# Ordering of the layer-1 raw weight loads on the SP queue against the end of the layer-0 routing phase

A Trainium2 kernel in raw Bass, reviewed for correctness before it was run.

## The reference

~~~python
import numpy as np
import jax
import jax.numpy as jnp
def _softmax(x, axis=-1):
    return jax.nn.softmax(x, axis=axis)
def _gelu(x):
    return jax.nn.gelu(x, approximate=True)
def _silu(x):
    return jax.nn.silu(x)
def _sigmoid(x):
    return jax.nn.sigmoid(x)
def _layernorm(x, axis=-1, eps=1e-05):
    m = jnp.mean(x, axis=axis, keepdims=True)
    v = jnp.var(x, axis=axis, keepdims=True)
    return (x - m) / jnp.sqrt(v + eps)
def _scatter_add(tgt, idx, src, axis=0):
    return tgt.at[idx].add(src)
def _segment_sum(src, seg, n):
    return jax.ops.segment_sum(src, seg, n)
kernel_name = 'mk_seq_postln_d2_jaxref_r8_7d7fbb'
def setup_inputs(seed: int=0):
    np.random.seed(seed)
    _w = jnp.asarray
    def _L0_attn_setup():
        import jax, jax.numpy as jnp
        import numpy as np
        N_HEADS = 16
        N_KV_HEADS = 4
        MAX_TIMESCALE = 10000.0
        def rms_norm(x):
            var = jnp.mean(jnp.square(x.astype(jnp.float32)), axis=-1, keepdims=True)
            return (x * jax.lax.rsqrt(var + 1e-06)).astype(x.dtype)
        def rotate_half(x):
            x1, x2 = jnp.split(x, 2, axis=-1)
            return jnp.concatenate([-x2, x1], axis=-1)
        def sine_table(features, length):
            fraction = jnp.arange(0, features, 2, dtype=jnp.float32) / features
            inv_freq = 1.0 / MAX_TIMESCALE ** fraction
            sinusoid = jnp.arange(length, dtype=jnp.float32)[:, None] * inv_freq[None, :]
            sinusoid = jnp.concatenate([sinusoid, sinusoid], axis=-1)
            return (jnp.sin(sinusoid), jnp.cos(sinusoid))
        key = jax.random.key(seed)
        ks = jax.random.split(key, 5)
        B, T, C = (2, 128, 256)
        N, K = (N_HEADS, N_KV_HEADS)
        H = C // N
        init_std = np.sqrt(2.0 / (5.0 * C))
        wang_std = 2.0 / 24 / np.sqrt(N * H)
        x = jax.random.normal(ks[0], (B, T, C), dtype=jnp.float32)
        q_kernel = jax.random.normal(ks[1], (C, N * H), dtype=jnp.float32) * init_std
        k_kernel = jax.random.normal(ks[2], (C, K * H), dtype=jnp.float32) * init_std
        v_kernel = jax.random.normal(ks[3], (C, K * H), dtype=jnp.float32) * init_std
        out_kernel = jax.random.normal(ks[4], (N * H, C), dtype=jnp.float32) * wang_std
        return {'x': x, 'q_kernel': q_kernel, 'k_kernel': k_kernel, 'v_kernel': v_kernel, 'out_kernel': out_kernel}
    _L0_attn_in = _L0_attn_setup()
    def _L0_ffn_setup():
        import jax, jax.numpy as jnp
        import numpy as np
        E, H, I = (8, 256, 512)
        TOP_K = 1
        B, S = (1, 256)
        key = jax.random.key(seed)
        ks = jax.random.split(key, 7)
        std = 0.02
        return {'hidden_states': jax.random.normal(ks[0], (B, S, H), dtype=jnp.float32), 'router_w': jax.random.normal(ks[1], (E, H), dtype=jnp.float32) * std, 'gate_up_proj': jax.random.normal(ks[2], (E, H, 2 * I), dtype=jnp.float32) * std, 'down_proj': jax.random.normal(ks[3], (E, I, H), dtype=jnp.float32) * std, 'shared_gate_w': jax.random.normal(ks[4], (H, I), dtype=jnp.float32) * std, 'shared_up_w': jax.random.normal(ks[5], (H, I), dtype=jnp.float32) * std, 'shared_down_w': jax.random.normal(ks[6], (I, H), dtype=jnp.float32) * std}
    _L0_ffn_in = _L0_ffn_setup()
    def _L1_attn_setup():
        import jax, jax.numpy as jnp
        import numpy as np
        HIDDEN = 256
        NUM_HEADS = 16
        HEAD_DIM = HIDDEN // NUM_HEADS
        key = jax.random.key(seed)
        ks = jax.random.split(key, 5)
        B, S, H = (2, 256, HIDDEN)
        qkv_bound = float(np.sqrt(6.0 / (H + 3 * H)))
        out_bound = float(np.sqrt(6.0 / (H + H)))
        return {'x': jax.random.normal(ks[0], (B, S, H), dtype=jnp.float32), 'W_qkv': jax.random.uniform(ks[1], (3 * H, H), minval=-qkv_bound, maxval=qkv_bound, dtype=jnp.float32), 'b_qkv': jnp.zeros((3 * H,), dtype=jnp.float32), 'W_out': jax.random.uniform(ks[2], (H, H), minval=-out_bound, maxval=out_bound, dtype=jnp.float32), 'b_out': jnp.zeros((H,), dtype=jnp.float32)}
    _L1_attn_in = _L1_attn_setup()
    def _L1_ffn_setup():
        import jax, jax.numpy as jnp
        import numpy as np
        BLOCK = 64
        def dequant4bit(q, scale):
            return (q.astype(jnp.float32) - 7.5) * jnp.repeat(scale, BLOCK, axis=1)
        key = jax.random.key(seed)
        ks = jax.random.split(key, 11)
        B, S, D, H, R = (4, 256, 256, 1024, 16)
        return {'x1': jax.random.normal(ks[0], (B, S, D), jnp.float32), 'w_up_q': jax.random.randint(ks[1], (H, D), 0, 16, dtype=jnp.int32), 'w_up_scale': jax.random.uniform(ks[2], (H, D // BLOCK), jnp.float32) * 0.02, 'b_up': jax.random.normal(ks[3], (H,), jnp.float32) * 0.01, 'w_up_lora_a': jax.random.normal(ks[4], (D, R), jnp.float32) * 0.02, 'w_up_lora_b': jax.random.normal(ks[5], (R, H), jnp.float32) * 0.02, 'w_down_q': jax.random.randint(ks[6], (D, H), 0, 16, dtype=jnp.int32), 'w_down_scale': jax.random.uniform(ks[7], (D, H // BLOCK), jnp.float32) * 0.02, 'b_down': jax.random.normal(ks[8], (D,), jnp.float32) * 0.01, 'w_down_lora_a': jax.random.normal(ks[9], (H, R), jnp.float32) * 0.02, 'w_down_lora_b': jax.random.normal(ks[10], (R, D), jnp.float32) * 0.02}
    _L1_ffn_in = _L1_ffn_setup()
    _d = {'L0_attn_x': _L0_attn_in['x'], 'L0_attn_q_kernel': _L0_attn_in['q_kernel'], 'L0_attn_k_kernel': _L0_attn_in['k_kernel'], 'L0_attn_v_kernel': _L0_attn_in['v_kernel'], 'L0_attn_out_kernel': _L0_attn_in['out_kernel'], 'L0_ffn_router_w': _L0_ffn_in['router_w'], 'L0_ffn_gate_up_proj': _L0_ffn_in['gate_up_proj'], 'L0_ffn_down_proj': _L0_ffn_in['down_proj'], 'L0_ffn_shared_gate_w': _L0_ffn_in['shared_gate_w'], 'L0_ffn_shared_up_w': _L0_ffn_in['shared_up_w'], 'L0_ffn_shared_down_w': _L0_ffn_in['shared_down_w'], 'L1_attn_W_qkv': _L1_attn_in['W_qkv'], 'L1_attn_b_qkv': _L1_attn_in['b_qkv'], 'L1_attn_W_out': _L1_attn_in['W_out'], 'L1_attn_b_out': _L1_attn_in['b_out'], 'L1_ffn_w_up_q': _L1_ffn_in['w_up_q'], 'L1_ffn_w_up_scale': _L1_ffn_in['w_up_scale'], 'L1_ffn_b_up': _L1_ffn_in['b_up'], 'L1_ffn_w_up_lora_a': _L1_ffn_in['w_up_lora_a'], 'L1_ffn_w_up_lora_b': _L1_ffn_in['w_up_lora_b'], 'L1_ffn_w_down_q': _L1_ffn_in['w_down_q'], 'L1_ffn_w_down_scale': _L1_ffn_in['w_down_scale'], 'L1_ffn_b_down': _L1_ffn_in['b_down'], 'L1_ffn_w_down_lora_a': _L1_ffn_in['w_down_lora_a'], 'L1_ffn_w_down_lora_b': _L1_ffn_in['w_down_lora_b']}
    _x0 = _d['L0_attn_x']
    _d['L0_attn_x'] = jax.random.normal(jax.random.fold_in(jax.random.key(seed), 1), (4, 512, 256), dtype=_x0.dtype)
    del _x0
    return _d
def reference(L0_attn_x, L0_attn_q_kernel, L0_attn_k_kernel, L0_attn_v_kernel, L0_attn_out_kernel, L0_ffn_router_w, L0_ffn_gate_up_proj, L0_ffn_down_proj, L0_ffn_shared_gate_w, L0_ffn_shared_up_w, L0_ffn_shared_down_w, L1_attn_W_qkv, L1_attn_b_qkv, L1_attn_W_out, L1_attn_b_out, L1_ffn_w_up_q, L1_ffn_w_up_scale, L1_ffn_b_up, L1_ffn_w_up_lora_a, L1_ffn_w_up_lora_b, L1_ffn_w_down_q, L1_ffn_w_down_scale, L1_ffn_b_down, L1_ffn_w_down_lora_a, L1_ffn_w_down_lora_b):
    def _L0_attn_ref(x, q_kernel, k_kernel, v_kernel, out_kernel):
        import jax, jax.numpy as jnp
        import numpy as np
        N_HEADS = 16
        N_KV_HEADS = 4
        MAX_TIMESCALE = 10000.0
        def rms_norm(x):
            var = jnp.mean(jnp.square(x.astype(jnp.float32)), axis=-1, keepdims=True)
            return (x * jax.lax.rsqrt(var + 1e-06)).astype(x.dtype)
        def rotate_half(x):
            x1, x2 = jnp.split(x, 2, axis=-1)
            return jnp.concatenate([-x2, x1], axis=-1)
        def sine_table(features, length):
            fraction = jnp.arange(0, features, 2, dtype=jnp.float32) / features
            inv_freq = 1.0 / MAX_TIMESCALE ** fraction
            sinusoid = jnp.arange(length, dtype=jnp.float32)[:, None] * inv_freq[None, :]
            sinusoid = jnp.concatenate([sinusoid, sinusoid], axis=-1)
            return (jnp.sin(sinusoid), jnp.cos(sinusoid))
        B, T, C = x.shape
        N, K = (N_HEADS, N_KV_HEADS)
        G = N // K
        H = C // N
        q = rms_norm(jnp.dot(x, q_kernel))
        k = rms_norm(jnp.dot(x, k_kernel))
        v = jnp.dot(x, v_kernel)
        q = q.reshape(B, T, K, G, H)
        k = k.reshape(B, T, K, H)
        v = v.reshape(B, T, K, H)
        sin, cos = sine_table(H, T)
        qcos = cos[None, :, None, None, :]
        qsin = sin[None, :, None, None, :]
        kcos = cos[None, :, None, :]
        ksin = sin[None, :, None, :]
        q = (q * qcos + rotate_half(q) * qsin).astype(x.dtype)
        k = (k * kcos + rotate_half(k) * ksin).astype(x.dtype)
        scale = jax.lax.rsqrt(jnp.array(H, dtype=jnp.float32)).astype(q.dtype)
        logits = jnp.einsum('btkgh,bskh->bkgts', q * scale, k)
        probs = jax.nn.softmax(logits.astype(jnp.float32), axis=-1).astype(logits.dtype)
        encoded = jnp.einsum('bkgts,bskh->btkgh', probs, v)
        encoded = encoded.reshape(B, T, N * H)
        return jnp.dot(encoded, out_kernel)
    def _L0_ffn_ref(hidden_states, router_w, gate_up_proj, down_proj, shared_gate_w, shared_up_w, shared_down_w):
        import jax, jax.numpy as jnp
        import numpy as np
        E, H, I = (8, 256, 512)
        TOP_K = 1
        B, S = (1, 256)
        orig_shape = hidden_states.shape
        x = hidden_states.reshape(-1, H)
        T = x.shape[0]
        logits = x @ router_w.T
        top_vals, top_idx = jax.lax.top_k(logits, TOP_K)
        scores = jnp.full_like(logits, -jnp.inf)
        scores = scores.at[jnp.arange(T)[:, None], top_idx].set(top_vals)
        scores = jax.nn.sigmoid(scores.astype(jnp.float32)).astype(logits.dtype)
        xr = x[None, :, :] * scores.T[:, :, None]
        gate_up = jnp.einsum('eth,ehf->etf', xr, gate_up_proj)
        gate, up = jnp.split(gate_up, 2, axis=-1)
        routed = jnp.einsum('etf,efh->eth', up * jax.nn.silu(gate), down_proj)
        routed_sum = routed.sum(axis=0)
        shared = jax.nn.silu(x @ shared_gate_w) * (x @ shared_up_w) @ shared_down_w
        return (shared + routed_sum).reshape(orig_shape)
    def _L1_attn_ref(x, W_qkv, b_qkv, W_out, b_out):
        import jax, jax.numpy as jnp
        import numpy as np
        HIDDEN = 256
        NUM_HEADS = 16
        HEAD_DIM = HIDDEN // NUM_HEADS
        B, S, H = x.shape
        qkv = x @ W_qkv.T + b_qkv
        q, k, v = jnp.split(qkv, 3, axis=-1)
        def to_heads(t):
            return t.reshape(B, S, NUM_HEADS, HEAD_DIM).transpose(0, 2, 1, 3)
        q, k, v = (to_heads(q), to_heads(k), to_heads(v))
        scale = HEAD_DIM ** (-0.5)
        scores = jnp.einsum('bnqd,bnkd->bnqk', q, k) * scale
        causal = jnp.triu(jnp.ones((S, S), dtype=bool), k=1)
        scores = jnp.where(causal, -jnp.inf, scores)
        attn = jax.nn.softmax(scores, axis=-1)
        out = jnp.einsum('bnqk,bnkd->bnqd', attn, v)
        out = out.transpose(0, 2, 1, 3).reshape(B, S, H)
        return out @ W_out.T + b_out
    def _L1_ffn_ref(x1, w_up_q, w_up_scale, b_up, w_up_lora_a, w_up_lora_b, w_down_q, w_down_scale, b_down, w_down_lora_a, w_down_lora_b):
        import jax, jax.numpy as jnp
        import numpy as np
        BLOCK = 64
        def dequant4bit(q, scale):
            return (q.astype(jnp.float32) - 7.5) * jnp.repeat(scale, BLOCK, axis=1)
        w_up = dequant4bit(w_up_q, w_up_scale).T
        y1 = x1 @ w_up + b_up + x1 @ w_up_lora_a @ w_up_lora_b
        x2 = jax.nn.relu(y1)
        w_down = dequant4bit(w_down_q, w_down_scale).T
        y2 = x2 @ w_down + b_down + x2 @ w_down_lora_a @ w_down_lora_b
        return y2
    x = L0_attn_x
    x = _layernorm(x + _L0_attn_ref(x, L0_attn_q_kernel, L0_attn_k_kernel, L0_attn_v_kernel, L0_attn_out_kernel), axis=-1)
    x = _layernorm(x + _L0_ffn_ref(x, L0_ffn_router_w, L0_ffn_gate_up_proj, L0_ffn_down_proj, L0_ffn_shared_gate_w, L0_ffn_shared_up_w, L0_ffn_shared_down_w), axis=-1)
    x = _layernorm(x + _L1_attn_ref(x, L1_attn_W_qkv, L1_attn_b_qkv, L1_attn_W_out, L1_attn_b_out), axis=-1)
    x = _layernorm(x + _L1_ffn_ref(x, L1_ffn_w_up_q, L1_ffn_w_up_scale, L1_ffn_b_up, L1_ffn_w_up_lora_a, L1_ffn_w_up_lora_b, L1_ffn_w_down_q, L1_ffn_w_down_scale, L1_ffn_b_down, L1_ffn_w_down_lora_a, L1_ffn_w_down_lora_b), axis=-1)
    return x
_drawn_inputs = setup_inputs
def setup_inputs(seed=0):
    import zlib
    import numpy as np
    out = dict(_drawn_inputs(seed))
    spreads = {'L1_attn_b_qkv': (0.0, 0.1), 'L1_attn_b_out': (0.0, 0.1)}
    factors = {'L0_attn_q_kernel': 8.0,
     'L0_attn_k_kernel': 8.0,
     'L0_attn_v_kernel': 8.0,
     'L0_attn_out_kernel': 8.0,
     'L0_ffn_router_w': 6.694,
     'L0_ffn_gate_up_proj': 6.237,
     'L0_ffn_down_proj': 6.223,
     'L1_ffn_b_up': 7.415,
     'L1_ffn_w_up_lora_a': 2.68,
     'L1_ffn_w_up_lora_b': 2.676,
     'L1_ffn_b_down': 8.0,
     'L1_ffn_w_down_lora_a': 2.767,
     'L1_ffn_w_down_lora_b': 2.77,
     'L0_ffn_shared_gate_w': 8.0,
     'L0_ffn_shared_up_w': 8.0,
     'L0_ffn_shared_down_w': 8.0}
    for name, (base, spread) in spreads.items():
        noise = np.random.default_rng([zlib.crc32(name.encode()), seed]).standard_normal(out[name].shape)
        drawn = base * np.exp(spread * noise) if base else spread * noise
        out[name] = jnp.asarray(drawn.astype(out[name].dtype))
    for name, factor in factors.items():
        out[name] = (out[name] * factor).astype(out[name].dtype)
    return out
~~~

## The kernel before

This version failed with a data race:

~~~text
RaceCondition: Single-core race (core 0)
WRITE(arena) without proper synchronization with prior op READ(arena) which is PE instruction #965, but this WRITE is only synchronized with PE instructions through #964. The current op is SDMA packets on HWDGE queue of SP (qSPDynamicHW) engines 0,1,2,3,4,5,6,7,8,9,10,11,12,13,14,15 (#46 on engine 0).
Prior Instruction I-1853 :  PE Matmult wait:S[unit_free0]>=42 out=[dt.float32@ps_set+2560:[[4096, 128], [1, 23]]] in=[dt.float32@arena_set:[[53200, 23], [1, 23]], dt.float32@arena_set+49240:[[53200, 23], [1, 128]]] start_tensor_calc=True stop_tensor_calc=True is_transpose=True tile_size=(32, 128) tile_position=(0, 0)  update:S[unit_full0]++1
Current Instruction I-107 :  SP DMACopy out=[dt.int32@arena_set+48120:[[53200, 128], [1024, 2], [1, 1024]]] in=[dt.int32@in_w_down_q_set:[[1024, 128], [131072, 2], [1, 1024]]] queue=qSPDynamicHW mode=Copy oob_is_err=True cce_op=AluOpType.bypass single_packet=False ant_dge_precooked=True  update:S[layer1_raw_loaded]+=16
~~~

Parts that the change does not touch are left out, as marked.

~~~python
from contextlib import ExitStack
import numpy as np
import concourse.bass as bass
from concourse import mybir
F32 = mybir.dt.float32
BF16 = mybir.dt.bfloat16
I32 = mybir.dt.int32
U32 = mybir.dt.uint32
ALU = mybir.AluOpType
ACT = mybir.ActivationFunctionType
AX = mybir.AxisListType
P = 128
B = 4
S = 512
C = 256
NC_ = C // P
NT = S // P
TT = B * NT
NH = 16
HD = C // NH
KV0 = 4
QK0 = C + KV0 * HD
QKV0 = C + 2 * KV0 * HD
E = 8
FE = 512
NF = FE // P
MT = TT + E - 1
HID = 1024
NK = HID // P
RANK = 16
BLOCK = 64
HG = NH // 4
Q_PARTS = (0, 0, 0, 1, 1, 2)
K_PARTS = (0, 1, 2, 0, 1, 0)
STACK = 6 * HD
UNITS = 3
LN_EPS = 1e-5
RMS_EPS = 1e-6
NEG = -1e30
MAXES = [(qt, h, 4 // (qt + 1) if qt < 2 else 1) for qt in range(NT)
         for h in range(0, NH, 4 // (qt + 1) if qt < 2 else 1)]
A_START = """X0 X1 Q0 Q1 Q2 Q3 rp0 rp1 +X0 +X1 V0 K0 K1 rp2 T0 T1 +Q0 +Q1 +Q2 +Q3 +rp0 +rp1 +rp2"""
A_FIRST = """.rw0 | | | | | +K0 +K1 | >X0 | +T0 | +T1 | | >X1 | | | | | |"""
A_SECOND = """-F0 -F1 .V0 -G0 -F2 -F3 +Q0 | -G1 -P0 | -P1 +Q1 | +Q2 | +Q3 | +rp0 +rp1 +rp2 | -N0 -N1 | -R0 -Sg0 | -Sg1
-Sg2 -Sg3 | +K0 +K1 -Su0 | +T0 +T1 | -Su1 -Su2 | -Su3 | | -D0 | -D1 |"""
A_THIRD = """-F0 -F1 .V0 +X0 +X1 -G0 | -F2 -F3 +Q0 | -G1 -P0 | -P1 +Q1 | +Q2 | +Q3 +rp0 +rp1 +rp2 | -N0 -N1 | | -Sg0
-Sg1 -R0 -Sg2 -Sg3 | -Su0 | +K0 +K1 | +T0 +T1 -Su1 | -Su2 | -Su3 | -D0 | -D1 |"""
A_LAST = """.V0 -F0 -F1 | -G0 -F2 | | -F3 | -G1 -P0 -P1 | | -N0 | -N1 | -R0 -Sg0 | -Sg1 -Sg2 | -Sg3 | -Su0 -Su1 |
-Su2 | -Su3 | -D0 | -D1 |"""
A_END = """-F0 -F1 -G0 -F2 -F3 -G1 -P0 -P1 -N0 -N1 -R0 RK0 -Sg0 -Sg1 -Sg2 -Sg3 -Su0 -Su1 -Su2 -Su3 -D0 -D1 ID0 Wq0
Wq1 Wq2 Wo0"""
C_START = """Wb0 Wat0 Wat1 Wat2 Wu0 Wul0 Wu1 Wul1 Wu2 Wul2 Wu3 Wul3 cL0 Wd0 Wd1 cX0 cL1 Wd2 Wd3 cX1 cQ0 cQ1 cK0 cQ2
cK1 cQ3 cK2 cV0 cK3 cV1 Wdl0 Wdl1 +cL0 Wdl2 +cX0 +cL1 Wdl3 +cX1 m +cQ0 m +cK0 m m +cQ1 m m m m +cK1 m m
+cQ2 m m m +cK2 m m +cQ3 m m m m +cK3 m m m m m m m m m m m m m m m m m m m m +cV0 m m m m m cM0 +cV1"""
C_FIRST = """+m | | +m +m | +m | +m +m | +m +m +m +m | +m +m +m | +m +m +m +m +m | +m +m +m +m | +m +m +m | +m +m | +m
+m +m +m +m | +m +m +m | +m +m +m +m +m +m +m +m +m | +cM0 >cL0 | >cL1 |"""
C_SECOND = """-cF0 -cF1 +cX0 | -cG0 -cF2 -cF3 +cX1 +cQ0 | -cG1 +cK0 -cP0 +cQ1 | -cP1 +cK1 +cQ2 | +cQ3 +cK2 =cO0 +cK3 |
# ... lines 58 to 60 left out
C_THIRD = """-cF0 -cF1 +cX0 | -cG0 -cF2 -cF3 +cX1 +cQ0 | -cG1 +cK0 -cP0 +cQ1 | -cP1 +cK1 +cQ2 | +cQ3 +cK2 =cO0 +cK3 |
# ... lines 62 to 64 left out
C_LAST = """-cF0 -cF1 | -cG0 -cF2 | -cF3 -cG1 -cP0 | -cP1 =cO0 | =cO1 -cN0 -cN1 | -cH0 -cH1 | -cH2 | -cH3 | -cH4 |
-cH5 | | -cH6 | -cH7 | -cD0 | -cD1 -cO0 | -cD2 -cD3 |"""
C_END = """-cF0 -cF1 -cG0 -cF2 -cF3 -cP0 -cG1 -cP1 -cN0 -cI0 -cI1 -cI2 -cI3 -cI4 -cN1 -cI5 -cI6 -cI7 =cO1 -cI8 -cI9
-cI10 -cI11 -cD0 -cI12 -cI13 -cD1 -cI14 -cI15 -cO0 -cD2 -cD3 -cO1"""
DVE_ONLY = ("rp", "V", "cK", "cL", "cO")
# ... lines 70 to 106 left out
def post_ln_layers(nc, ins, out):
# ... lines 108 to 110 left out
    with ExitStack() as ctx:
        words = (nc.sbuf_bytes_remaining() if callable(nc.sbuf_bytes_remaining) else nc.sbuf_bytes_remaining) // 32 * 8 - 8
        arena = ctx.enter_context(nc.sbuf_tensor("arena", [P, words], F32))
        ps = ctx.enter_context(nc.psum_tensor("ps", [P, 8, 512], F32))
# ... lines 115 to 206 left out
        cmp = place([24, E])
        ej = place([24])
        ej_i = place([24], I32)
        xg = place([2, C])
        xg_t = place([2, NC_, P])
        sg = place([2, FE])
        hh = place([2, FE])
        hh_t = place([2, NF, P])
        yg = place([2, C])
        assert top[0] <= zone_end, (top[0], zone_end)
        top[0] = zone_end
        w1_qkv = place([NC_, 3 * C])
        w1_o = place([NC_, C])
        w_up = place([NC_, HID])
        w_dn = place([NK, C])
        b_qk = place([4])
        b_up = place([NK])
        raw_at = top[0]
        n_qkv = place([6, C])
        n_o = place([2, C])
        n_up = place([NK, C])
        n_ups = place([NK, C // BLOCK])
        n_dn = place([2, HID])
        n_dns = place([2, HID // BLOCK])
        n_ua = place([2, RANK])
        n_ub = place([HID])
        n_da = place([NK, RANK])
        n_db = place([C])
        ua_t = place([C])
        da_t = place([HID])
        raw_end = top[0]
        assert top[0] <= small_at, (top[0], small_at)
        n_b = onehot.rearrange("p t e -> p (t e)")
        top[0] = gu_at
        cq_stack = place([2, NH, S], BF16)
        ck_stack = place([2, NH, S], BF16)
        assert top[0] <= dn_at
        top[0] = dn_at
        cv_aug = place([2, NT, NH, 2 * HD])
        hid_t = place([NK, S])
        assert top[0] <= after_dn
        top[0] = zone
        bv_b = place([C])
        bo_b = place([C])
        bd_b = place([C])
        yrow = place([NT, C])
        c_x_t = place([NC_, S])
        c_a_t = place([NC_, S])
        c_x3_t = place([NC_, S])
        y2 = place([NT, C])
        mneg = place([NT, NH])
        mparts = place([NT, 2, NH], BF16)
        m_t = place([S], BF16)
        cattn = place([2, C])
        cresid = place([S])
        qf = [place([S])]
        assert top[0] <= zone_end, (top[0], zone_end)
        top[0] = raw_at
        cparts = place([2, 3, S], BF16)
        cprobs = place([2, 4, S])
        co_sb = place([HG, S])
        qf += [place([S])]
        assert top[0] <= raw_end
        top[0] = end_a
        scr = nc.dram_tensor("parts_dram", [B, 3, 2 * C, S], BF16).ap()
        xs_dram = nc.dram_tensor("xs_dram", [TT * P, C], F32).ap()
        id_dram = nc.dram_tensor("id_dram", [MT * P, 1], F32).ap()
        yg_dram = nc.dram_tensor("yg_dram", [MT * P, C], F32).ap()
        def sem(name):
            return ctx.enter_context(nc.semaphore(name))
        s_ident = sem("identity_loaded")
        s_const = sem("rope_tables_and_triangle_loaded")
        s_small = sem("small_operands_loaded")
        s_x = [sem(f"x_loaded{b}") for b in range(B)]
        s_w0 = sem("attn_weights_loaded")
        s_w1 = sem("shared_weights_loaded")
        s_gu = sem("gate_up_loaded")
        s_dn = sem("down_loaded")
        s_zero = sem("slots_zeroed")
        s_zrow = sem("zero_row_ready")
        s_xs = sem("xs_in_dram")
        s_idr = sem("ids_loaded")
        s_ones = sem("ones_ready")
        unit_full = [sem(f"unit_full{i}") for i in range(UNITS)]
        unit_free = [sem(f"unit_free{i}") for i in range(UNITS)]
        rope_done = sem("rope_done")
        v_ready = sem("v_ready")
        s_full = [sem(f"scores_full{i}") for i in range(2)]
        exp_done = [sem(f"exp_done{i}") for i in range(2)]
        masked = sem("probs_masked")
        pv_done = sem("pv_done")
        o_evac = sem("o_evacuated")
        x1_ready = sem("x1_ready")
        silu_done = sem("silu_done")
        topped = sem("top_ready")
        exp_sc = sem("score_exp_ready")
        xs_ready = sem("xs_ready")
        dve = sem("dve_chain")
        poolc = sem("pool_chain")
        slots_ready = sem("slots_ready")
        experts_ready = sem("experts_ready")
        s_scat = sem("rows_scattered")
        xg_in = [sem(f"xg_loaded{i}") for i in range(2)]
        xgt_ps = sem("xg_transposed")
        xgt_sb = sem("xgT_ready")
        g_full = sem("gate_full")
        u_full = sem("up_full")
        sg_ready = sem("gate_silu_ready")
        h_done = sem("h_ready")
        ht_ps = sem("h_transposed")
        ht_sb = sem("hT_ready")
        y_full = sem("expert_out_full")
        y_sb = sem("expert_out_ready")
        y_st = [sem(f"expert_out_stored{i}") for i in range(2)]
        s_proj = sem("layer1_projections_loaded")
        s_nat = sem("layer1_raw_loaded")
        s_bias = sem("layer1_bias_loaded")
        deq = sem("dequantised")
        bqk_ready = sem("qk_bias_ready")
        gathered = sem("rows_gathered")
        x2_ready = sem("x2_ready")
        cparts_ready = sem("cparts_ready")
        cs_scr = [sem(f"cparts_in_dram{i}") for i in range(2)]
        cs_stack = [sem(f"cstacks_loaded{i}") for i in range(2)]
        m_parts = sem("max_parts_ready")
        s_m = sem("max_rows_loaded")
        kones = sem("k_ones_ready")
        x3_ready = sem("x3_ready")
        y_ready = sem("y_ready")
        s_out = sem("out_stored")
        def qk_columns(i):
            return slice(C, QK0) if i == 0 else slice(P * (i - 1), P * i)
        def qk_width(i):
            return KV0 * HD if i == 0 else P
        def bank(step):
            return ps[:, 8 - UNITS + unit_no[step] % UNITS, :]
        def take(pe, step):
            u = unit_no[step]
            if u >= UNITS:
                pe.wait_ge(unit_free[u % UNITS], u // UNITS)
            return ps[:, 8 - UNITS + u % UNITS, :]
        def filled(eng, step):
            u = unit_no[step]
            eng.wait_ge(unit_full[u % UNITS], u // UNITS + 1)
            return ps[:, 8 - UNITS + u % UNITS, :]
        def consumed(eng, step):
            u = unit_no[step]
            eng.wait_ge(unit_free[u % UNITS], u // UNITS + 1)
        def full_of(step):
            return unit_full[unit_no[step] % UNITS]
        def free_of(step):
            return unit_free[unit_no[step] % UNITS]
        block = ctx.enter_context(nc.Block())
        head0, headc = NT * HG, NT * HG
        @block.sync
        def _(sp):
            x_rows = ins["x"].rearrange("b (t p) c -> b p t c", p=P)
            sp.dma_start(ident, ins["ident"]).then_inc(s_ident, 16)
            sp.dma_start(x_sb[:, 0:NT, :], x_rows[0]).then_inc(s_x[0], 16)
            sp.dma_start(w_qkv[:, :, 0:C], ins["q_kernel"].rearrange("(c p) n -> p c n", p=P)).then_inc(s_w0, 16)
            sp.dma_start(w_qkv[:, :, C:QK0], ins["k_kernel"].rearrange("(c p) n -> p c n", p=P)).then_inc(s_w0, 16)
            sp.dma_start(w_qkv[:, :, QK0:QKV0], ins["v_kernel"].rearrange("(c p) n -> p c n", p=P)).then_inc(s_w0, 16)
            for dst, name in ((cosb, "cos"), (sinb, "sin"), (upper, "upper"), (kmask, "kmask")):
                sp.dma_start(dst, ins[name]).then_inc(s_const, 16)
            for dst, src in ((w_o, ins["out_kernel"].rearrange("(c p) n -> p c n", p=P)), (tok_id, ins["tok_id"]),
                             (n_rw[0:E], ins["router_w"]), (iotae, ins["iotae"]), (iotaj, ins["iotaj"])):
                sp.dma_start(dst, src).then_inc(s_small, 16)
            for b in range(1, B):
                sp.dma_start(x_sb[:, NT * b:NT * b + NT, :], x_rows[b]).then_inc(s_x[b], 16)
            sp.dma_start(s_gate, ins["shared_gate_w"].rearrange("(c p) n -> p c n", p=P)).then_inc(s_w1, 16)
            sp.dma_start(s_up, ins["shared_up_w"].rearrange("(c p) n -> p c n", p=P)).then_inc(s_w1, 16)
            sp.dma_start(s_down, ins["shared_down_w"].rearrange("(c p) n -> p c n", p=P)).then_inc(s_w1, 16)
            def stack(step, dst, order, row, nh, s_done):
                for j in range(6):
                    sp.dma_start(dst[HD * j:HD * (j + 1), 0:nh, :],
                                 scr[step, order[j], row:row + nh * HD, :].rearrange("(h d) n -> d h n", d=HD))\
                      .then_inc(s_done, 16)
            def gate_up_load(experts):
                for e in experts:
                    sp.dma_start(gu[:, e, :, :], ins["gate_up_proj"][e].rearrange("(c p) n -> p c n", p=P))\
                      .then_inc(s_gu, 16)
            def xs_store(b):
                sp.wait_ge(xs_ready, b + 1)
                sp.dma_start(xs_dram[S * b:S * (b + 1), :].rearrange("(t p) c -> p t c", p=P), xs).then_inc(s_xs, 16)
            sp.wait_ge(s_zrow, 1)
            sp.dma_start(id_dram.rearrange("(j p) a -> j (p a)", p=P), id_row[0:MT, :]).then_inc(s_zero, 16)
            gate_up_load(range(E - 1))
            for b in range(B - 1):
                xs_store(b)
            sp.wait_ge(pv_done, head0 * B)
            gate_up_load((7,))
            for e in range(E):
                sp.dma_start(dn[:, e, :, :], ins["down_proj"][e].rearrange("(f p) n -> p f n", p=P)).then_inc(s_dn, 16)
            xs_store(3)
            sp.wait_ge(s_scat, 16 * TT)
            sp.dma_start(id_row[0:MT, :], id_dram.rearrange("(j p) a -> j (p a)", p=P)).then_inc(s_idr, 16)
            consumed(sp, ("D", B - 1, 0))
            consumed(sp, ("D", B - 1, 1))
            sp.dma_start(n_qkv, ins["W_qkv"].rearrange("(r p) n -> p r n", p=P)).then_inc(s_proj, 16)
            sp.dma_start(n_o, ins["W_out"].rearrange("(r p) n -> p r n", p=P)).then_inc(s_proj, 16)
            for dst, src in ((n_up.bitcast(I32), ins["w_up_q"].rearrange("(r p) n -> p r n", p=P)),
                             (n_ups, ins["w_up_scale"].rearrange("(r p) n -> p r n", p=P)),
                             (n_dn.bitcast(I32), ins["w_down_q"].rearrange("(r p) n -> p r n", p=P)),
                             (n_dns, ins["w_down_scale"].rearrange("(r p) n -> p r n", p=P)),
                             (n_ua, ins["w_up_lora_a"].rearrange("(r p) n -> p r n", p=P)),
                             (n_ub[0:RANK], ins["w_up_lora_b"]),
                             (n_da, ins["w_down_lora_a"].rearrange("(r p) n -> p r n", p=P)),
                             (n_db[0:RANK], ins["w_down_lora_b"]),
                             (n_b[0:4], ins["b_qkv"][0:2 * C].rearrange("(r p) -> r p", p=P)),
                             (n_b[4:4 + NK], ins["b_up"].rearrange("(r p) -> r p", p=P))):
                sp.dma_start(dst, src).then_inc(s_nat, 16)
            def y_store(j, half):
                sp.wait_ge(y_sb, j + 1)
                sp.dma_start(yg_dram[bass.ds(j * P, P), :], yg[:, half, :]).then_inc(y_st[half], 16)
            y_store(0, 0)
            with sp.Fori(0, 10) as i:
                for d in (1, 2):
                    y_store(2 * i + d, d % 2)
            y_store(21, 1)
            y_store(22, 0)
            sp.wait_ge(y_full, MT)
            for dst, src in ((bv_b, ins["b_qkv"][2 * C:3 * C]), (bo_b, ins["b_out"]), (bd_b, ins["b_down"])):
                sp.dma_start(dst, src.rearrange("(a n) -> a n", a=1).to_broadcast([P, C])).then_inc(s_bias, 16)
            for step in c_steps:
                n, b, i = step
                if n == "cK":
                    sp.wait_ge(cparts_ready, 4 * b + i + 1)
                    sp.dma_start(scr[b, :, P * i:P * (i + 1), :].rearrange("r p n -> p r n"), cparts[:, i % 2, :, :])\
                      .then_inc(cs_scr[i % 2], 16)
                    if i == 3:
                        sp.wait_ge(cs_scr[0], 32 * (b + 1))
                        sp.wait_ge(cs_scr[1], 32 * (b + 1))
                        if b >= 2:
                            sp.wait_ge(pv_done, head0 * B + headc * (b - 1))
                        stack(b, cq_stack[:, b % 2], Q_PARTS, 0, NH, cs_stack[b % 2])
                        stack(b, ck_stack[:, b % 2], K_PARTS, C, NH, cs_stack[b % 2])
                elif n == "cM":
                    consumed(sp, step)
                    for j in range(2):
                        sp.dma_start(cq_stack[STACK + j:STACK + j + 1, b % 2, :, :], m_t[NH * j:NH * (j + 1), :])\
                          .then_inc(s_m, 16)
                elif n == "cO":
                    sp.wait_ge(y_ready, 2 * b + i + 1)
                    sp.dma_start(out.rearrange("b (t p) c -> b p t c", p=P)[b][:, 2 * i:2 * i + 2, :],
                                 y2[:, 2 * i:2 * i + 2, :]).then_inc(s_out, 16)
            sp.wait_ge(s_out, 32 * B)
        @block.tensor
        def _(pe):
            def transposes(step, pieces):
                dst = take(pe, step)
                for col, src, idn, rows in pieces:
                    n = src.shape[0]
                    last = nc.tensor.transpose(dst[0:rows, col:col + n], src, idn)
                last.then_inc(full_of(step), 1)
            def products(step, groups):
                dst = take(pe, step)
                for (rows, lo, hi), pairs in groups:
                    for n, (a, w) in enumerate(pairs):
                        last = nc.tensor.matmul(dst[0:rows, lo:hi], a, w, start=(n == 0), stop=(n == len(pairs) - 1))
                last.then_inc(full_of(step), 1)
            def cols(t):
                return slice(P * t, P * (t + 1))
            pe.wait_ge(s_ident, 16)
            for step in a_steps:
                n, b, i = step
                if n == "rw":
                    pe.wait_ge(s_small, 80)
                    transposes(step, [(E * c, n_rw[0:E, cols(c)], ident[0:E, 0:E], P) for c in range(2)])
                elif n == "X":
                    pe.wait_ge(s_x[b], 16)
                    transposes(step, [(P * (2 * t + c), x_sb[:, NT * b + 2 * i + t, cols(c)], ident, P)
                                for t in range(2) for c in range(2)])
                elif n == "Q":
                    consumed(pe, ("X", b, 0))
                    consumed(pe, ("X", b, 1))
                    pe.wait_ge(s_w0, 48)
                    products(step, [((P, 0, QKV0), [(x_t[:, c, cols(i)], w_qkv[:, c, :]) for c in range(2)])])
                elif n == "K":
                    pe.wait_ge(rope_done, 3 * b + 1)
                    transposes(step, [(P * t, k_rep[:, t, cols(i)], ident, P) for t in range(NT)])
                elif n == "T":
                    pe.wait_ge(rope_done, 3 * b + i + 2)
                    transposes(step, [(P * t, rot[:, t, cols(i)], ident, P) for t in range(NT)])
                elif n == "attS":
                    hg, kt = i // NT, i % NT
                    if kt == 0 and hg % 2 == 0:
                        consumed(pe, ("K", b, hg // 2))
                        consumed(pe, ("T", b, hg // 2))
                    if head0 * b + i:
                        pe.wait_ge(exp_done[0], head0 * b + i)
                        pe.wait_ge(exp_done[1], head0 * b + i)
                    for g in range(4):
                        rows = slice(32 * g, 32 * g + 32)
                        last = nc.tensor.matmul(ps[:, g, :], k_z[rows, b % 2, hg // 2, hg % 2, cols(kt)],
                                                q_t[rows, b % 2, hg // 2, :], start=True, stop=True)
                        if g % 2:
                            last.then_inc(s_full[g // 2], 1)
                elif n == "attP":
                    k = head0 * b + i
                    hg, kt = i // NT, i % NT
                    if i == 0:
                        pe.wait_ge(v_ready, b + 1)
                    if kt == 0 and HG * b + hg >= 1:
                        pe.wait_ge(o_evac, HG * b + hg)
                    for g in range(4):
                        if g % 2 == 0:
                            pe.wait_ge(exp_done[g // 2], k + 1)
                        last = nc.tensor.matmul(ps[32 * g:32 * g + 32, 4, :], v_aug[:, kt, hg, :],
                                                (probs0, probs1)[i % 2][:, g, :], start=(kt == 0), stop=(kt == NT - 1))
                    last.then_inc(pv_done, 1)
                elif n == "F":
                    pe.wait_ge(o_evac, HG * (b + 1))
                    transposes(step, [(P * hg, o_sb[:, hg, cols(i)], ident, P) for hg in range(HG)])
                elif n == "G":
                    consumed(pe, ("F", b, 2 * i))
                    consumed(pe, ("F", b, 2 * i + 1))
                    transposes(step, [(P * (2 * t + c), attn[:, t, cols(c)], ident, P)
                                for t in range(2) for c in range(2)])
                elif n == "P":
                    consumed(pe, ("G", b, i))
                    products(step, [((P, C * t, C * (t + 1)),
                                     [(a_t[:, c, cols(2 * i + t)], w_o[:, c, :]) for c in range(2)]) for t in range(2)])
                elif n == "N":
                    pe.wait_ge(x1_ready, 2 * b + i + 1)
                    transposes(step, [(P * (2 * t + c), x_sb[:, NT * b + 2 * i + t, cols(c)], ident, P)
                                for t in range(2) for c in range(2)])
                elif n == "R":
                    consumed(pe, ("N", b, 0))
                    consumed(pe, ("N", b, 1))
                    products(step, [((P, E * t, E * (t + 1)), [(x1_t[:, c, cols(t)], rw_t[:, c, :]) for c in range(2)])
                                    for t in range(NT)])
                elif n in ("Sg", "Su"):
                    pe.wait_ge(s_w1, 48)
                    w = s_gate if n == "Sg" else s_up
                    products(step, [((P, 0, S), [(w[:, c, cols(i)], x1_t[:, c, :]) for c in range(2)])])
                elif n == "D":
                    for f in range(NF):
                        consumed(pe, ("Su", b, f))
                    products(step, [((P, C * t, C * (t + 1)), [(h_t[:, f, cols(2 * i + t)], s_down[:, f, :])
                                                              for f in range(NF)]) for t in range(2)])
                elif n == "RK":
                    consumed(pe, ("R", B - 1, 0))
                    pe.wait_ge(topped, 2 * B)
                    pe.wait_ge(s_const, 64)
                    pe.wait_ge(s_ones, 2)
                    flat = onehot.rearrange("p t e -> p (t e)")
                    products(step, [((P, 0, P), [(upper, flat)]), ((P, P, 2 * P), [(ones, flat)])])
                elif n == "ID":
                    pe.wait_ge(s_idr, 16)
                    transposes(step, [(0, id_row[0:MT, :], ident[0:MT, 0:MT], P)])
                elif n == "Wq":
                    pe.wait_ge(s_proj, 32)
                    transposes(step, [(P * (2 * r + c), n_qkv[:, 2 * i + r, cols(c)], ident, P)
                                for r in range(2) for c in range(2)])
                elif n == "Wo":
                    transposes(step, [(P * (2 * r + c), n_o[:, r, cols(c)], ident, P)
                                for r in range(2) for c in range(2)])
            def xg_turn(j, half, n, i):
                pe.wait_ge(xg_in[half], 16 * (i + 1))
                if n:
                    pe.wait_ge(xgt_sb, j)
                for c in range(2):
                    last = nc.tensor.transpose(ps[:, 4, cols(c)], xg[:, half, cols(c)], ident)
                last.then_inc(xgt_ps, 1)
            def gate_or_up(j, half, n, up, e):
                if not up:
                    pe.wait_ge(xgt_sb, j + 1)
                    if n >= 2:
                        pe.wait_ge(h_done, j - 1)
                for c in range(2):
                    last = nc.tensor.matmul(ps[:, 2 * half + up, :], xg_t[:, half, c, :],
                                            gu[:, e, c, FE * up:FE * (up + 1)], start=(c == 0), stop=(c == 1))
                last.then_inc(u_full if up else g_full, 1)
            def h_turn(j, half, n):
                pe.wait_ge(h_done, j + 1)
                if n:
                    pe.wait_ge(ht_sb, j)
                for f in range(NF):
                    last = nc.tensor.transpose(ps[:, 5, cols(f)], hh[:, half, cols(f)], ident)
                last.then_inc(ht_ps, 1)
            def down(j, half, n, e):
                pe.wait_ge(ht_sb, j + 1)
                if n >= 2:
                    pe.wait_ge(y_sb, j - 1)
                for f in range(NF):
                    last = nc.tensor.matmul(ps[:, 6 + half, 0:C], hh_t[:, half, f, :], dn[:, e, f, :],
                                            start=(f == 0), stop=(f == NF - 1))
                last.then_inc(y_full, 1)
            def expert(j):
                return pe.value_load(ej_i[0:1, bass.ds(j, 1)], min_val=0, max_val=E - 1)
            pe.wait_ge(experts_ready, 1)
            pe.wait_ge(s_gu, 16 * E)
            pe.wait_ge(s_dn, 16 * E)
            for last in (("Wq", 0, 1), ("Wq", 0, 2), ("Wo", 0, 0)):
                consumed(pe, last)
            e0 = expert(0)
            xg_turn(0, 0, 0, 0)
            gate_or_up(0, 0, 0, 0, e0)
            gate_or_up(0, 0, 0, 1, e0)
            xg_turn(1, 1, 1, 0)
            def tile_body(j, half, n, i, last=0):
# ... lines 608 to 846 left out
        def _(v):
# ... lines 848 to 900 left out
            for step in a_steps:
# ... lines 902 to 1000 left out
                elif n == "RK":
# ... lines 1002 to 1033 left out
                    nc.vector.tensor_copy(ej_i, ej).then_inc(experts_ready, 1)
                elif n == "ID":
                    nc.vector.tensor_copy(ids, filled(v, step)[:, 0:MT]).then_inc(free_of(step), 1)
                elif n in ("Wq", "Wo"):
# ... lines 1038 to 1169 left out
        def _(pool):
# ... lines 1171 to 1173 left out
            for t in range(TT):
                nc.gpsimd.indirect_dma_start(out=id_dram, out_offset=bass.IndirectOffsetOnAxis(ap=slot_i[:, t:t + 1], axis=0),
                                             in_=tok_id[:, t:t + 1], in_offset=None).then_inc(s_scat, 16)
            consumed(pool, ("ID", 0, 0))
            pool.wait_ge(s_xs, 16 * B)
            for j in range(MT):
# ... lines 1180 to 1224 left out
_NAMES = {
# ... lines 1226 to 1234 left out
def shape_constants():
# ... lines 1236 to 1245 left out
    return {
        "ident": np.eye(P, dtype=f), "upper": (i[:, None] < i[None, :]).astype(f), "cos": tiled(cos), "sin": tiled(sin),
        "kmask": np.stack([(i // HD) % 2 == 0, (i // HD) % 2 == 1], axis=1).astype(f),
        "iotae": np.tile(np.arange(E, dtype=f), (P, 1)), "tok_id": np.ascontiguousarray(np.arange(TT * P, dtype=f).reshape(TT, P).T), "iotaj": np.tile(np.arange(24, dtype=f), (P, 1)),
    }
def build(nc, arrays):
    args = {n: nc.dram_tensor(f"in_{n}", a.shape, mybir.dt.from_np(a.dtype), kind="ExternalInput").ap()
            for n, a in arrays.items()}
    out = nc.dram_tensor("out_0", (B, S, C), F32, kind="ExternalOutput").ap()
# ... lines 1255 to 1267 left out
~~~

## The change

The raw layer-1 weights are loaded into arena words that layer 0 has finished with, while the expert phase is starting. The SP queue now also waits until the token-id transpose unit has been consumed before it issues the ten loads counted by `s_nat`. The projection weights `n_qkv` and `n_o` stay ahead of this wait, so the `Wq` and `Wo` transposes can still start early.

~~~diff
--- before.py
+++ after.py
@@ -403,8 +403,9 @@
             consumed(sp, ("D", B - 1, 0))
             consumed(sp, ("D", B - 1, 1))
             sp.dma_start(n_qkv, ins["W_qkv"].rearrange("(r p) n -> p r n", p=P)).then_inc(s_proj, 16)
             sp.dma_start(n_o, ins["W_out"].rearrange("(r p) n -> p r n", p=P)).then_inc(s_proj, 16)
+            consumed(sp, ("ID", 0, 0))
             for dst, src in ((n_up.bitcast(I32), ins["w_up_q"].rearrange("(r p) n -> p r n", p=P)),
                              (n_ups, ins["w_up_scale"].rearrange("(r p) n -> p r n", p=P)),
                              (n_dn.bitcast(I32), ins["w_down_q"].rearrange("(r p) n -> p r n", p=P)),
                              (n_dns, ins["w_down_scale"].rearrange("(r p) n -> p r n", p=P)),
~~~

## The check

The check is the build for the chip, then a run in the instruction-level simulator with its race detector on. The run must end, and the outputs must be finite and agree with the reference within bounds. The ways it can end:

A. it passes
B. a data race: two accesses to the same memory (SBUF, PSUM or DRAM) that nothing orders, a PSUM bank conflict among them
C. a semaphore race: a wait that different increments can meet, or an increment or clear that is not ordered with a wait and can change what the wait sees
D. deadlock or hang: instructions wait on each other for ever, whether the build finds the cycle, the simulator stops, or the run times out
E. NaN or inf turns up in an output or on the way
F. wrong values: finite, but they differ from the reference by more than the check allows
G. a read of memory that was never written or still holds another tile's data, or an access out of bounds
H. the build refuses the kernel: no space, an operand or instruction that the hardware rules do not allow, or a check of the builder such as low-precision accumulation
I. the chip stops the program with an error

## The review, before the run

**The reported overlap.** The PE transpose reads `id_row` at arena words 49240 to 49367, and the `n_dn` load writes 48120 to 50167. Counting back from `n_dn` (`n_ups` 32, `n_up` 2048, `n_o` 512, `n_qkv` 1536), with no padding assumed, gives `raw_at` = 43992. `n_qkv` and `n_o` then end at 46040, and `n_up` and `n_ups` end at 48120. Only `n_dn` touches `id_row`, and the new wait stands before the loop that issues it.

**Does the wait cover the reader?** `take` waited for `unit_free0>=42`, so ID has u = 126, and `consumed` waits for `unit_free[0] >= 43`. The 43rd increment comes from the DVE line `nc.vector.tensor_copy(ids, filled(v, step)[:, 0:MT]).then_inc(free_of(step), 1)`. `filled` waits for `unit_full[0] >= 43`, which the ID transpose raises on completion. No later step can raise the count early: the next user of unit 0 is u = 129 (`Wq2`), and its `take` needs the same 43. The chain is PE read, DVE copy, SP write.

**Write after write on `id_row`.** The id load and `n_dn` share the SP queue. The Trainium skill ("DMA: Bandwidth & Descriptors") says a shared queue does not order two transfers' data. PE's `pe.wait_ge(s_idr, 16)` before ID closes this, because the new wait carries it on to SP. The early store from `id_row` to `id_dram` is older than the scatters and the reload.

**Deadlock.** ID needs `s_idr`, whose DMA SP issues before the new wait. That DMA needs `s_scat` at 256 from 16 Pool scatters, which depend on the RK results and not on raw weights. `A_END` puts ID after `-D1` and before `Wq0`, and SP already waits for both D units. `Wq` and `Wo` need only `s_proj` at 32, and both of those DMAs are issued before the new line. Pool's gathers wait for the same ID unit and for `s_xs` at 64, all four stores having been issued. None of the visible work up to ID waits for `s_nat`, so no cycle appears.

**Counts.** The edit adds no increments. `s_nat` still gets 10 × 16 = 160 and `s_proj` gets 32. The y stores are 1 + 20 + 2 = 23 = `MT`. The waits on `unit_free[0]` from SP, Pool and PE are all `>=` waits on a count that only grows.

**Other users of the raw range.** PE is ordered through ID. DVE is ordered through the ID copy, so its routing reads of `onehot` come before the `n_b` loads, provided they sit in the RK branch as the layout suggests. The PE reads of `onehot`, `upper` and `ones` are in RK, ahead of ID. The shared-expert weights, `x1_t` and `h_t` feed nothing after D.

**Least trusted place.** `ids` is written by the ID copy and read by Pool gathers through the expert phase. If it were placed beside `id_row`, the `n_dn` load would race with those reads. Its placement is not shown. Layer 0 keeps a small area above `raw_end` (about 52920 of 53200 words), and 23 words fit there. The loads after `n_dn` (`n_dns` to `n_db`, words 50168 to about 51640, and the two `n_b` loads), the gathers and the whole expert and layer-1 part come after the earlier stop. That run gives no evidence for them.

**Routing data.** `id_dram` is filled for all 23 × 128 slots before the scatters, assuming Pool's unseen preamble waits for `s_zero`. A padding slot reads token 0 rather than unwritten memory. Ids up to 2047 are exact in fp32 through the transpose and copy. `xs_dram` has all 2048 rows stored before a gather starts.

**Numerics, shapes, build.** No operand, dtype or shape changes. The edit adds one semaphore wait of a form SP already uses for D.

Chances: A 0.68, B 0.16, C 0.02, D 0.04, E 0.01, F 0.04, G 0.03, H 0.01, I 0.01.

Forecast: A.

## The result

The version gave wrong values.

~~~text
output 0 (4, 512, 256): relative error 1.028e+00 (under 2e-2 is asked for); farthest at (1, 450, 143): -1.4348387718200684 for 3.4690768718719482
~~~

## The repair

A later version passed the same check. Against the failing version:

~~~diff
--- before.py
+++ after.py
@@ -253,25 +253,24 @@
         c_x_t = place([NC_, S])
         c_a_t = place([NC_, S])
         c_x3_t = place([NC_, S])
         y2 = place([NT, C])
         mneg = place([NT, NH])
         mparts = place([NT, 2, NH], BF16)
         m_t = place([S], BF16)
         cattn = place([2, C])
         cresid = place([S])
-        qf = [place([S])]
+        qf = [place([S]), place([S])]
         assert top[0] <= zone_end, (top[0], zone_end)
         top[0] = raw_at
         cparts = place([2, 3, S], BF16)
         cprobs = place([2, 4, S])
         co_sb = place([HG, S])
-        qf += [place([S])]
         assert top[0] <= raw_end
         top[0] = end_a
         scr = nc.dram_tensor("parts_dram", [B, 3, 2 * C, S], BF16).ap()
         xs_dram = nc.dram_tensor("xs_dram", [TT * P, C], F32).ap()
         id_dram = nc.dram_tensor("id_dram", [MT * P, 1], F32).ap()
         yg_dram = nc.dram_tensor("yg_dram", [MT * P, C], F32).ap()
         def sem(name):
             return ctx.enter_context(nc.semaphore(name))
         s_ident = sem("identity_loaded")
~~~

## Which parts matter

Each of these was run through the same check:

- only the part of the repair at lines 262 to 262 (from `qf = [place([S])]`) of the failing version: passed the check
- only the part of the repair at lines 268 to 268 (from `qf += [place([S])]`) of the failing version: was refused by the build ("IndexError: list index out of range /   line 1264, in kernel: build(nc, arrays) /   line 1255, in build: post_ln_layers(nc, args, out)")

## Why

**The fault.** The second `qf` buffer shares words with `da_t`, which is still to be read. After `top[0] = raw_at`, four buffers are laid over the raw weights: `cparts`, `cprobs`, `co_sb` and `qf += [place([S])]`. Counted in words from `raw_at`, assuming no padding:

- `cparts` takes 1536 words, `cprobs` 4096 and `co_sb` 2048, so `qf[1]` covers 7680 to 8191.
- In the raw layout `n_qkv` to `n_db` end at 7647. `ua_t` covers 7648 to 7903 and `da_t` 7904 to 8927.

So `qf[1]` covers words 32 to 255 of `ua_t` and words 0 to 287 of `da_t`. With `raw_at` at 43992, which the `n_dn` address 48120 in the earlier race message implies, the `da_t` overlap is words 51896 to 52183.

**The order of events.** The step bodies are left out, so the roles here are read from names, sizes and schedule. `C_START` puts `Wat0 Wat1 Wat2` right after `Wb0`. Their three units fit the transposes of the two low-rank `a` matrices into `ua_t` (256 columns) and `da_t` (1024 columns).

`Wul0` to `Wul3` come next, before any `cQ`, so `ua_t` is finished with. The schedule then runs `cQ0 cQ1 cK0 cQ2 cK1 cQ3 cK2 cV0 cK3 cV1 Wdl0`. That is the pattern of two `qf` slots: `cQ` fills one and `cK` splits it. `cQ1` and `cQ3` therefore write `qf[1]` before `Wdl0` reads `da_t`.

The low-rank part of the down weights then uses projection values for hidden rows 0 to 287. As an estimate, `da_t` has a deviation near 0.02 × 2.767 = 0.055, while a projected value is near 0.7. The fold into `w_dn` serves every batch, so a large relative error is plausible, and everything stays finite.

No race was reported. That fits accesses ordered through the unit semaphores: the order is fixed, only the contents are wrong. `arena` is one tensor, so the overlap is also not a read of unwritten or out-of-bounds memory.

**The change under review** is not the cause. The placement lines are the same before and after it. The earlier version stopped at the `n_dn` race, so its output was never compared. With the added wait the run reached the comparison.

**The repair.** `qf = [place([S]), place([S])]` puts the second buffer in the zone region beside the first. Run alone, this line passed. It cures the fault, because the projection steps no longer write over `da_t`.

Deleting `qf += [place([S])]` is tidying. Run alone, it left one buffer and the build stopped with `IndexError: list index out of range`. That shows the code picks an index above 0 by a rule that does not follow the length of the list. The full repair passes with two entries, so index 2 is never used, and the third entry left in the line-262 run was idle.

**Not settled.** The lines that use `qf`, `ua_t` and `da_t` are not printed, and no run shows the overwritten words themselves. The runs settle that the place of `qf[1]` is the fault. That `da_t` is the victim rests on the arithmetic and on `C_START`. Moving the `Wdl` steps before `cQ1` should also help, but it was not run.

## On a chip

Yes. The overlap is in the addresses and the program order puts the overwrite before the read, so a chip would fold the same wrong low-rank factor into the down weights, with nothing in the shown code to raise an error. This rests on the code's layout and schedule; no chip run is shown.

## The review in hindsight

The review computed the raw layout correctly up to `raw_end` at about 52920, and its reasoning on the new wait was borne out: the run ended with no race reported.

The miss is in "Other users of the raw range", which lists only layer-0 readers. The layer-1 buffers placed at the same `top[0] = raw_at` a few lines lower were never laid out. "Numerics, shapes, build. No operand, dtype or shape changes" is true of the edit, but it says nothing about the unchanged code. Yet the review itself said of the expert and layer-1 part, "That run gives no evidence for them", and still gave F only 0.04.

Summing the second overlay (1536 + 4096 + 2048 = 7680, then 512 for `qf[1]`, which ends at 8191) against `da_t` at 7904 would have shown the overlap. `C_START`, printed above, has `cQ1` and `cQ3` before `Wdl0`, which suggests that it matters. The place named as least trusted, `ids`, was not the fault.

## What to carry to other kernels

When a fix removes an early stop, the code behind that stop has not yet been checked, so review it as if it were new. Where one arena is laid out several times from the same start, add up the offsets of every overlay and compare the first write of each later buffer with the last scheduled read of each earlier one. A race detector that stays silent says at most that the accesses it saw are ordered; an ordered overwrite of live data is no race and can show up as nothing but wrong values.
